# A change to a kernel

A Trainium2 kernel in raw Bass. Each change is traced through the code before it is run; then its result is given, and at the end why.

## The inputs

From the reference program:

~~~python
kernel_name = 'mk_gnn_resnorm_d2_gnn_r8_248d2e'
~~~

The reference program's inputs, by name, type and shape:

~~~text
x: float32 [6250, 256]
src: int32 [200000]
dst: int32 [200000]
edge_type_6: int32 [200000]
edge_type_64: int32 [200000]
L0_gnn_query_emb: float32 [256]
L0_gnn_Wq: float32 [256, 256]
L0_gnn_bq: float32 [256]
L0_gnn_Wk: float32 [256, 256]
L0_gnn_bk: float32 [256]
L0_gnn_Wv: float32 [256, 256]
L0_gnn_bv: float32 [256]
L0_gnn_rel_w: float32 [64, 64]
L0_gnn_Wo: float32 [256, 256]
L0_gnn_bo: float32 [256]
L0_gnn_gamma: float32 [256]
L0_gnn_beta: float32 [256]
L1_gnn_W: float32 [6, 256, 256]
L1_gnn_b: float32 [6, 256]
L1_gnn_in_proj_w: float32 [768, 256]
L1_gnn_in_proj_b: float32 [768]
L1_gnn_attn_out_w: float32 [256, 256]
L1_gnn_attn_out_b: float32 [256]
L1_gnn_proj_w: float32 [256, 256]
L1_gnn_proj_b: float32 [256]
~~~

## The kernel

This version passes the check below. Parts that the changes do not touch are left out, as marked.

~~~python
from contextlib import ExitStack
import concourse.bass as bass
from concourse import mybir
ALU = mybir.AluOpType
ACT = mybir.ActivationFunctionType
AXX = mybir.AxisListType.X
F32 = mybir.dt.float32
BF16 = mybir.dt.bfloat16
I32 = mybir.dt.int32
U16 = mybir.dt.uint16
P = 128
N = 6250
E = 200000
D = 256
H = 4
HD = D // H
R6 = 6
# ... lines 18 to 23 stand in the diff
NB = -(-N // P)
# ... lines 25 to 33 stand in the diff
SBW = 12
UN = 250
NU = N // UN
NW = NU * SBW
# ... lines 38 to 44 left out
G0, G1 = -(-K0 // P), -(-(K1 + 24) // P)
# ... lines 46 to 53 left out
    def sb(self, name, shape, dt=F32):
        return self.ctx.enter_context(self.nc.sbuf_tensor(f"{self.tag}_{name}", shape, dt))
    def ps(self, name, shape, dt=F32):
        return self.ctx.enter_context(self.nc.psum_tensor(f"{self.tag}_{name}", shape, dt))
    def sem(self, name):
        if not self.give_back:
            return self.ctx.enter_context(self.nc.semaphore(f"{self.tag}_{name}"))
        self.sems.append(self.nc.alloc_semaphore(f"{self.tag}_{name}"))
        return self.sems[-1]
# ... lines 63 to 65 left out
class Count:
    def __init__(self, sem):
        self.sem, self.n = sem, 0
    def up(self, ins):
        self.n += 1
        ins.then_inc(self.sem, 1)
        return self.n
def past(i, n):
    return not isinstance(i, int) or i >= n
# ... lines 75 to 81 stand in the diff
        ends = s.sb("ends", [P, NW], U16)
        before = s.sb("before", [P, NW], I32)
        slot = s.sb("slot", [P, NW], I32)
        ubase = s.sb("ubase", [1, NU, 2], I32)
# ... lines 86 to 89 left out
        whole = s.sb("whole", [P, NU])
# ... lines 91 to 95 left out
        of_unit = s.sb("of_unit", [NU, 3, SBW])
# ... lines 97 to 103 stand in the diff
        junk = s.sb("junk", [P, 512])
        pcol_i = s.sb("pcol_i", [P, 1], I32)
# ... lines 106 to 113 left out
        diag = [s.sb(f"diag{i}", [P, 4, P]) for i in range(2)]
        srow = s.sb("srow", [P, GB1 * P])
# ... lines 116 to 124 left out
        rng = [s.sb(f"rng{L}", [P, G1]) for L in range(2)]
# ... lines 126 to 144 stand in the diff
        kv = [s.sb(f"kv{i}", [P, KV]) for i in range(2)]
        qs = [s.sb(f"qs{i}", [P, 4, 2, 2, WQ]) for i in range(2)]
        rt = [s.sb(f"rt{i}", [R64, 4, P]) for i in range(2)]
        p_b = s.ps("pb", [P, 512])
        p_rows = s.ps("prows", [P, 512])
        p_t = s.ps("pt", [P, 512])
# ... lines 151 to 157 stand in the diff
        pe = Count(s.sem("pe_done"))
        gathered = [s.sem(f"gathered{i}") for i in range(GB0 + GB1)]
        rows_in = [s.sem(f"rows_in{i}") for i in range(G0)]
        rows0_out = s.sem("rows0_out")
        tables_out = s.sem("tables_out")
        w_in = s.sem("w_in")
        x_zero = s.sem("x_zero")
        x_in = [s.sem(f"x_in{i}") for i in range(2)]
# ... lines 166 to 170 left out
        kv_done = s.sem("kv_done")
# ... lines 172 to 174 left out
        out_q = [s.sem(f"out_q{i}") for i in range(2)]
# ... lines 176 to 182 stand in the diff
        NR = (NQ, NW)
# ... lines 184 to 186 left out
        def each(eng, body):
            body(0, 0, True, P)
            body(1, 1, True, P)
            with eng.Fori(1, NB // 2 - 1) as k:
                body(k * 2, 0, False, P)
                body(k * 2 + 1, 1, False, P)
            body(NB - 3, 0, False, P)
            body(NB - 2, 1, False, P)
            body(NB - 1, 0, False, N - (NB - 1) * P)
# ... lines 196 to 198 left out
        with nc.Block() as block:
            @block.vector
            def _(eng):
                v = nc.vector
                def link(ins):
                    eng.wait_ge(dve.sem, dve.up(ins))
                    return dve.n
# ... lines 206 to 228 left out
                def starts(L):
                    for g in range(GB[L]):
                        at = L * GB0 + g
                        eng.wait_ge(gathered[at], 16)
                        link(v.tensor_copy(found[:, :], found_i[:, at, :]))
                        link(v.tensor_scalar(junk[:, :], found[:, :], bounds[:, L, g:g + 1], 0.0,
                                             ALU.is_lt, ALU.add, accum_out=cnt2[:, L, g:g + 1]))
                    link(v.scalar_tensor_tensor(start[:, L, 0:GB[L]], crow[:, L, 0:GB[L]], 512.0, cnt2[:, L, 0:GB[L]],
                                                ALU.mult, ALU.add))
                    plan["starts", L] = diagonals(L, start[:, L, :], 0, GB[L])
# ... lines 239 to 245 stand in the diff
                                         ALU.logical_shift_right))
# ... lines 247 to 329 left out
                def layer1_lists():
# ... lines 331 to 338 left out
                    plan["lists1"] = link(v.tensor_tensor(keep[:, 1:G1 * P], rngrow[:, 1:G1 * P],
# ... lines 340 to 349 stand in the diff
                        link(v.scalar_tensor_tensor(rf[:, 0, :], rf[:, 0, :], float(R6), rf[:, 2, :],
                                                    ALU.mult, ALU.add))
# ... lines 352 to 359 stand in the diff
                        link(v.tensor_copy(dst[:, P * g:P * g + P], p_rows[:, P * k:P * k + P]))
                    plan["taken", L, g] = dve.n
                def all_rows(L):
                    for g in range(GK[L]):
                        make_rows(L, g)
# ... lines 365 to 372 stand in the diff
                plan["ident"] = link(v.tensor_scalar(t.ident[:, :], t.iota[:, 0:P], t.col[:, 0:1], None, ALU.is_equal))
# ... lines 374 to 380 left out
                link(v.tensor_copy(heads[:, :], p_b[:, 0:HEADS]))
# ... lines 382 to 391 stand in the diff
                ranges(0)
# ... lines 393 to 401 left out
            def _(eng):
                eng.iota(pcol_i[:, :], [[0, 1]], base=0, channel_multiplier=1).then_inc(iota_done, 2)
# ... lines 404 to 427 stand in the diff
                        if g >= G0:
# ... lines 429 to 450 stand in the diff
                                         start=True, stop=True))
                    for L in range(2):
# ... lines 453 to 459 left out
                        if 0 <= at < GK[L]:
                            eng.wait_ge(dve.sem, plan["rows", L, at])
# ... lines 462 to 471 stand in the diff
                    eng.wait_ge(x_in[par], (i // 2) * 16 + 16)
# ... lines 473 to 477 left out
                def tile(i):
# ... lines 479 to 485 left out
                    for k in range(2):
                        for c in range(2):
                            mm = eng.matmul(p_q[:, P * k:P * k + P], w[:, c, 2 * D + P * k:2 * D + P * k + P],
# ... lines 489 to 495 stand in the diff
                    mm.then_inc(kv_ps, 1)
                    of_tables(2 * i + 1)
# ... lines 498 to 503 stand in the diff
                            rel[:, :], qs[par][:, :, k, :, :], start=True, stop=True)
                    mm.then_inc(r_ps, 1)
                assert ROWS[1] + G1 <= 2 * NB
# ... lines 507 to 513 stand in the diff
            @block.scalar
# ... lines 515 to 529 stand in the diff
# ... lines 530 to 533 left out
                def tile(i, par, first, rows):
# ... lines 535 to 538 left out
                    for k in range(2):
                        for e in range(2):
                            rows_ = slice(HD * e, HD * e + HD)
                            act(qs[par][rows_, :, k, e, :],
                                p_q[rows_, P * k:P * k + P].rearrange("p (w n) -> p w n", w=4),
                                ACT.Identity, bias=bq8[rows_, k:k + 1], scale=0.125).then_inc(q_done, 1)
                    if another(i):
                        enhance(i + 1, 1 - par)
# ... lines 547 to 558 stand in the diff
                    act(rt[par][:, :, :].rearrange("p w c -> p (w c)"), p_r[par][0:R64, :],
                        ACT.Copy).then_inc(rt_done, 1)
# ... lines 561 to 567 stand in the diff
                    eng.wait_ge(out_r[par], 16 * ((NB + 1 - par) // 2))
            @block.sync
# ... lines 570 to 583 stand in the diff
                    if rows < P:
                        eng.wait_ge(x_zero, 1)
                    eng.dma_start(x[par][0:rows, :], a["x"][bass.ds(i * P, rows), :]).then_inc(x_in[par], 16)
# ... lines 587 to 611 stand in the diff
                eng.wait_ge(rows0_out, 32)
                eng.wait_ge(tables_out, 16 * 7)
def attend_phase(nc, a, t):
    with ExitStack() as ctx:
        s = Scope(nc, ctx, "at", give_back=True)
        CH = 4
        GN = K0 // CH
        U = 8
# ... lines 620 to 626 stand in the diff
        row = [s.sb(f"row{i}", [P, 2 * CH * C0], BF16) for i in range(4)]
# ... lines 628 to 641 left out
        p_k = [s.ps(f"p_k{i}", [P, 512]) for i in range(2)]
# ... lines 643 to 649 left out
        row_in = [s.sem(f"row_in{i}") for i in range(4)]
# ... lines 651 to 667 left out
        cleared = s.sem("cleared")
        setup = s.sem("setup")
# ... lines 670 to 681 left out
        with nc.Block() as block:
            @block.gpsimd
            def _(eng):
                def gather(u, j, m):
# ... lines 686 to 690 left out
                    if past(u, U):
                        eng.wait_ge(o_ps, (u - U) * 2 + 2)
                        eng.sem_inc(t.pool_on, 1)
# ... lines 694 to 700 stand in the diff
            @block.sync
            def _(eng):
                eng.dma_start(bk[:, :], a["L0_gnn_bk"].rearrange("(k p) -> p k", p=P),
                              allow_slow_non_contiguous=True).then_inc(bk_in, 16)
                eng.sem_inc(stored, 1)
                def load(w, b, free):
                    if past(w, 4):
                        eng.wait_ge(rec_in, w * 8)
                    if free is not None:
                        eng.wait_ge(s_ps, free)
                    eng.dma_start(rec[:, b:b + 4, 0:P], t.q0[bass.ds(w * P, 4 * P), :].rearrange("(w p) c -> p w c", p=P)
                                  ).then_inc(rec_in, 16)
                    eng.dma_start(rec[0:R64, b:b + 4, P:2 * P],
                                  t.r0[bass.ds(w * R64, 4 * R64), :].rearrange("(w p) c -> p w c", p=R64)
                                  ).then_inc(rec_in, 16)
# ... lines 716 to 721 left out
                def values(of, w, n, top_value, low=0):
                    return nc.values_load_multi_w_load_instructions(
                        of[0:1, bass.ds(w, n)], engines=[mybir.EngineType.SP], min_val=low, max_val=top_value,
                        skip_runtime_bounds_check_because=why)[1]
# ... lines 726 to 734 left out
                def update_constants():
# ... lines 736 to 742 left out
                    eng.dma_start(t.bv[:, :], a["L0_gnn_bv"].rearrange("(k p) -> p k", p=P),
                                  allow_slow_non_contiguous=True).then_inc(t.uw_in, 16)
                    eng.dma_start(t.br[:, :], a["L1_gnn_b"].rearrange("r o -> (r o)").partition_broadcast(P)
# ... lines 746 to 755 stand in the diff
# ... lines 756 to 768 left out
            def _(eng):
                def turn_keys(u, j):
                    eng.wait_ge(kv_in[j], (u - j) * 8 + 64)
                    for k, taken in enumerate((kt_low, kt_high)):
# ... lines 773 to 779 stand in the diff
# ... lines 780 to 797 left out
                def weigh(u, j):
                    eng.wait_ge(pt_done, u + 1)
                    for b in range(2):
                        if past(u, 1):
                            eng.wait_ge(acc_done, u * CH - CH + 2 * b + 2)
                        for c in range(2 * b, 2 * b + 2):
# ... lines 804 to 810 stand in the diff
                        turn_shares(u - BEHIND, (j - BEHIND) % U)
                    if exists(u + 1) and exists(u) and not (isinstance(u, int) and u + 1 == GN):
                        turn_keys(u + 1, (j + 1) % U)
                    if exists(u):
# ... lines 815 to 821 stand in the diff
            def _(eng):
                act = nc.scalar.activation
                def load_rows(n, b):
# ... lines 825 to 832 stand in the diff
# ... lines 833 to 886 left out
            def _(eng):
                v = nc.vector
                def set_rows(m, part):
                    v.tensor_copy(idx[:, 4 * CH * part:4 * CH * part + 4 * CH], t.src0[:, bass.ds(m * 2 * CH, 4 * CH)]
                                  ).then_inc(idx_set, 1)
# ... lines 892 to 935 left out
                def group(u, j, m):
# ... lines 937 to 949 left out
# ... lines 950 to 955 stand in the diff
                eng.wait_ge(setup, 2)
                v.tensor_scalar(mask[:, :], t.iota[:, 0:WQ], col64[:, 0:1], -BIG, ALU.not_equal, ALU.mult
                                ).then_inc(setup, 1)
# ... lines 959 to 962 left out
                ins.then_inc(cleared, 1)
                v.memset(acc[:, ACCS - 1, :], 0.0).then_inc(cleared, 1)
# ... lines 965 to 973 stand in the diff
                run(eng, group)
def update_phase(nc, a, t):
# ... lines 976 to 988 stand in the diff
        rden = s.sb("rden", [P, H])
        own = s.sb("own", [P, D])
        mean = s.sb("mean", [P, D])
# ... lines 992 to 1009 left out
        p_r = [s.ps(f"pr{i}", [P, 512]) for i in range(3)]
        w_in, x_in = t.uw_in, t.ux_in
# ... lines 1012 to 1014 left out
        row_step = s.sem("row_step")
# ... lines 1016 to 1026 left out
        def each(eng, body):
            for j in range(3 * R):
                body(j, j % R, j // R, P)
            with eng.Fori(3, NB // R) as k:
                for j in range(R):
                    body(k * R + j, j, k, P)
            body(NB - 1, 0, NB // R, N - (NB - 1) * P)
        assert NB % R == 1
        with nc.Block() as block:
            @block.sync
            def _(eng):
# ... lines 1038 to 1046 left out
                def tile(i, b, k, rows):
# ... lines 1048 to 1052 left out
                    if rows < P:
# ... lines 1054 to 1070 stand in the diff
                each(eng, tile)
# ... lines 1072 to 1079 left out
            def _(eng):
                tt = nc.gpsimd.tensor_tensor
                def affine(i, b):
# ... lines 1083 to 1092 left out
                        eng.wait_ge(x1_done, (i - R) * 2 + 2)
# ... lines 1094 to 1100 stand in the diff
                    if past(i, 1):
                        affine(i - 1, (b - 1) % R)
                eng.wait_ge(w_in, 16 * 8)
# ... lines 1104 to 1155 left out
            def _(eng):
# ... lines 1157 to 1186 left out
                copy_rows(NB - 1, (NB - 1) % R)
# ... lines 1188 to 1199 stand in the diff
                    v.tensor_tensor(den[:, :].rearrange("p (k e) -> p k e", k=2), mass,
                                    none[:, :].rearrange("p (k e) -> p k e", k=2), ALU.add).then_inc(row_step, 1)
                    yield
                    eng.wait_ge(row_step, i * 5 + 2)
                    v.reciprocal(rden[:, :], den[:, :]).then_inc(row_step, 1)
# ... lines 1205 to 1213 stand in the diff
                    if past(i, 1):
                        eng.wait_ge(turned, i)
                    v.tensor_tensor(msg[:, :], mean[:, :], own[:, :], ALU.add).then_inc(msg_done, 1)
# ... lines 1217 to 1296 left out
def relate_mix_phase(nc, a, out, t):
    with ExitStack() as ctx:
        s = Scope(nc, ctx, "rm")
        SN = SBW * WN
        SR = SBW * WR
        QP = 4 * WR
        HH = SN // 2
# ... lines 1304 to 1306 left out
        BANKS, XR, OR, AR, IR = 3, 25, 15, 25, 75
        src = s.sb("src", [P, G1 * P], I32)
        row = s.sb("row", [P, G1 * P])
        keep = s.sb("keep", [P, G1 * P])
        need = s.sb("need", [1, G1 * P // 5], U16)
        ends = s.sb("ends", [1, NW], U16)
        slot = s.sb("slot", [1, NW], I32)
        ubase = s.sb("ubase", [1, 2 * NU], I32)
# ... lines 1315 to 1342 left out
        rden = [s.sb(f"rden{i}", [WR, H]) for i in range(4)]
        gd = [s.sb(f"gd{i}", [WR, H, WN]) for i in range(4)]
        gt = [s.sb(f"gt{i}", [WR, GT]) for i in range(2)]
        srow = s.sb("srow", [WR, SBW, D])
# ... lines 1347 to 1365 left out
        x_in = [s.sem(f"x_in{i}") for i in range(XR // 5)]
        hot = s.sem("hot")
        summed = s.sem("summed")
# ... lines 1369 to 1371 left out
        w_in = s.sem("w_in")
# ... lines 1373 to 1410 left out
        def each(eng, turn):
            for r in range(LEAD):
                turn(0, r, None, r - (LEAD - SBW))
            frame(turn, 0)
            with eng.Fori(1, NU - 2) as i:
                frame(turn, i)
            frame(turn, NU - 2)
            frame(turn, NU - 1)
# ... lines 1419 to 1776 left out
                def set_rows(k, n):
                    v_.tensor_copy(idx[:, 25 * n % IR:25 * n % IR + 25], src[:, bass.ds(k * CHUNKS + n * 25, 25)]
                                   ).then_inc(idx_set, 1)
                    if past(k * 3 + n, 3):
                        eng.wait_ge(hot, k * 15 + n * 5 - 10)
                    v_.tensor_copy(rw[:, 25 * n % IR:25 * n % IR + 25], row[:, bass.ds(k * CHUNKS + n * 25, 25)]
                                   ).then_inc(rw_set, 1)
# ... lines 1784 to 1920 left out
def resnorm_gnn(nc, a, out):
# ... lines 1922 to 1929 stand in the diff
        t.q0 = nc.dram_tensor("q0", [NQ * P, P], F32, kind="Internal").ap()
        t.r0 = nc.dram_tensor("r0", [NQ * R64, P], F32, kind="Internal").ap()
        t.tables1 = [nc.dram_tensor(f"tables1_{k}", [P if k < 3 else 1, width], dt, kind="Internal").ap()
                     for k, (dt, width) in enumerate(((I32, G1 * P), (F32, G1 * P), (F32, G1 * P), (U16, G1 * P),
                                                      (U16, NW), (I32, NW), (I32, 2 * NU)))]
# ... lines 1935 to 1940 left out
        t.ident = s.sb("ident", [P, P])
        t.ident_b = s.sb("ident_b", [P, P], BF16)
        t.ones = s.sb("ones", [P, P])
# ... lines 1944 to 1949 left out
            t.fresh0 = s0.sb("fresh0", [P, 2 * G0 * P])
# ... lines 1951 to 1988 left out
~~~

## The check

Each version is built for the chip and then run in the instruction-level simulator with its race detector on. The run must end, and the outputs must be finite and agree with the reference within bounds. A version can fail by a data race, a semaphore race, a deadlock, NaN or inf, wrong values, a read of memory that it has not written, or a refusal by the build. The simulator fills memory that was never written with NaN and refuses most reads of bytes that still belong to an earlier tile. The race detector takes semaphore waits and drains, with what follows from them, as order. Queue order serves between TensorE's matmuls and transposes, except in the row-tile case below; on another engine it does not order a compute instruction's write after an earlier compute instruction's read, whatever the distance. It also counts as data races, when nothing orders them, two engines on one PSUM bank and 32-partition quadrant, reads included; two matmuls from different row tiles of one tiling mode into one bank and quadrant; and two Pool instructions in which different Q7 cores both read or both write the same 16 partitions, the cores being counted from each operand's start partition. A wait on an engine's compute instruction covers its earlier compute instructions. Most reads of SBUF or PSUM bytes last written under another tensor's name are refused, padding included.

## Change 1, to the kernel above

~~~diff
--- before.py
+++ after.py
@@ -18,6 +18,9 @@
 R64 = 64
 EPAD = 392 * 512
 HEADS = -(-E // 512)
+PADS = 64
+PADW = (EPAD - E) // PADS
+assert PADS * PADW == EPAD - E
 FAR = 1 << 20
 BIG = float(2 ** 100)
 EPS = 1e-5
@@ -25,9 +28,14 @@
 C0 = 128
 WQ = 32
 NQ = NB * P // WQ
+EP = 125
+EW = E // EP
+assert EP * EW == E
 K0 = -(-(E // C0 + NQ + 1) // 8) * 8
 VP = 2 * HD + 1
-KV = D + 2 * VP
+KV = 2 * D
+KVW = KV + 32
+VAT, KAT = (15, 400), 144
 RING = 16
 WN = 21
 WR = WN * R6
@@ -75,7 +83,10 @@
 def prepare_phase(nc, a, t):
     with ExitStack() as ctx:
         s = Scope(nc, ctx, "pre", give_back=True)
-        src1 = s.sb("src1", [P, G1 * P], I32)
+        shared = s.sb("shared", [P, EW * 4], I32)
+        src1 = shared[:, 0:G1 * P]
+        win_i = shared[0:1, G1 * P:G1 * P + G0 * P]
+        rload_i = shared[0:1, G1 * P + G0 * P:G1 * P + 2 * G0 * P]
         row1 = s.sb("row1", [P, G1 * P])
         keep = s.sb("keep", [P, G1 * P])
         need = s.sb("need", [P, G1 * P], U16)
@@ -97,7 +108,8 @@
         spread = s.sb("spread", [NU, NU, SBW])
         sorted_start = s.sb("sorted_start", [P, NW])
         base = s.sb("base", [P, NW + 1])
-        pad_i = s.sb("pad_i", [2, EPAD - E], I32)
+        pad_d = s.sb("pad_d", [PADS, PADW], I32)
+        pad_e = s.sb("pad_e", [PADS, PADW, 4], I32)
         heads_i = s.sb("heads_i", [1, HEADS], I32)
         heads_r = s.sb("heads_r", [1, HEADS])
         heads = s.sb("heads", [P, HEADS])
@@ -126,19 +138,19 @@
         e0f = s.sb("e0f", [P, G1])
         e0i = [s.sb(f"e0i{L}", [P, G1], I32) for L in range(2)]
         rngneg = [s.sb(f"rngneg{L}", [P, G1]) for L in range(2)]
-        rows_i = s.sb("rows_i", [P, G0, 3, P], I32)
+        rows_i = s.sb("rows_i", [P, G0, P, 4], I32)
+        plain = rows_i[:, :, :, :].rearrange("p g e k -> p (g e k)")[0:EP, 0:4 * EW].rearrange("p (k e) -> p k e", k=4)
+        joined = shared[0:EP, :].rearrange("p (e k) -> p e k", k=4)
         rows_f = [s.sb(f"rows_f{i}", [P, 3, P]) for i in range(2)]
         rows_b = s.sb("rows_b", [P, G0, 2, C0], BF16)
         rngrow = s.sb("rngrow", [P, G1 * P + 1])
-        win = s.sb("win", [1, G0 * P])
-        win_i = s.sb("win_i", [1, G0 * P], I32)
-        rload_i = s.sb("rload_i", [1, G0 * P], I32)
+        win = row1[0:1, 0:G0 * P]
         w = s.sb("w", [P, 2, 3 * D])
         bqcol = s.sb("bqcol", [P, 2])
         bq8 = s.sb("bq8", [P, 2])
         qcol = s.sb("qcol", [P, 2])
         qcol01 = s.sb("qcol01", [P, 2])
-        relc = s.sb("relc", [P, R64])
+        relr = s.sb("relr", [R64, 2, HD])
         rel = s.sb("rel", [P, R64])
         x = [s.sb(f"x{i}", [P, D]) for i in range(2)]
         enh = [s.sb(f"enh{i}", [P, 2, P]) for i in range(2)]
@@ -151,7 +163,12 @@
         p_q = s.ps("pq", [P, 512])
         p_kv = [s.ps(f"pkv{i}", [P, 512]) for i in range(2)]
         p_r = [s.ps(f"pr{i}", [P, 512]) for i in range(2)]
-        arrays_padded = s.sem("arrays_padded")
+        dst_padded = s.sem("dst_padded")
+        arrays_in = s.sem("arrays_in")
+        joined_done = s.sem("joined_done")
+        edges_out = s.sem("edges_out")
+        rel_ps = s.sem("rel_ps")
+        rel_done = s.sem("rel_done")
         heads_in = s.sem("heads_in")
         iota_done = s.sem("iota_done")
         dve = Count(s.sem("dve_done"))
@@ -176,7 +193,7 @@
         out_r = [s.sem(f"out_r{i}") for i in range(2)]
         setup = s.sem("setup")
         W_LOADS = 6 + 1 + 1 + 2
-        names = ("src", "dst", "edge_type_6", "edge_type_64")
+        names = ("edge_type_64", "src", "dst", "edge_type_6")
         plan = {}
         GK = (G0, G1)
         GB = (GB0, GB1)
@@ -239,7 +256,7 @@
                 def tile_counts(L):
                     nr, cs = NR[L], CS[L]
                     product()
-                    link(v.tensor_copy(srow[:, 0:P * GB[L]], p_b[:, 0:P * GB[L]]))
+                    link(v.tensor_copy(srow[:, 0:P * GB[L]], (p_b, p_rows)[L][:, 0:P * GB[L]]))
                     link(v.tensor_tensor(tiles[:, 0:nr], srow[:, 1:nr + 1], srow[:, 0:nr], ALU.subtract))
                     link(v.tensor_scalar(num_i[:, 0:nr], tiles[:, 0:nr], float(cs - 1), None, ALU.add))
                     link(v.tensor_scalar(shr_i[:, 0:nr], num_i[:, 0:nr], cs.bit_length() - 1, None,
@@ -340,10 +357,11 @@
                                                           rngrow[:, 0:G1 * P - 1], ALU.is_equal))
                 def make_rows(L, g):
                     rf = rows_f[g % 2]
-                    eng.wait_ge(rows_in[g % G0], 48 * (1 + L + g // G0))
-                    link(v.tensor_copy(rf[:, :, :], rows_i[:, g % G0, :, :]))
+                    eng.wait_ge(rows_in[g % G0], 16 * (1 + L + g // G0))
+                    link(v.tensor_copy(rf[:, :, :].rearrange("p k e -> p e k"), rows_i[:, g % G0, :, L:L + 3]))
                     plan["read", L, g] = dve.n
-                    link(v.tensor_scalar(rf[:, 1, :], rf[:, 1, :], rngneg[L][:, g:g + 1], None, ALU.add))
+                    dst = rf[:, 2 - L, :]
+                    link(v.tensor_scalar(dst, dst, rngneg[L][:, g:g + 1], None, ALU.add))
                     if L == 1:
                         link(v.scalar_tensor_tensor(rf[:, 1, :], rf[:, 1, :], float(R6), rf[:, 2, :],
                                                     ALU.mult, ALU.add))
@@ -352,8 +370,8 @@
                         plan["rows", L, g] = dve.n
                     else:
                         plan["rows", L, g] = dve.n
-                        link(v.tensor_scalar(rf[:, 1, :], rf[:, 1, :], float(WQ), None, ALU.min))
-                        plan["rows_b"] = link(v.tensor_copy(rows_b[:, g, :, :], rf[:, 1:3, :]))
+                        link(v.tensor_scalar(dst, dst, float(WQ), None, ALU.min))
+                        plan["rows_b"] = link(v.tensor_copy(rows_b[:, g, :, :], rf[:, 0:3:2, :]))
                 def take_rows(L, g):
                     product()
                     for dst, k in ((t.src0, 0),) if L == 0 else ((src1, 0), (row1, 1)):
@@ -365,8 +383,9 @@
                         if g:
                             take_rows(L, g - 1)
                     take_rows(L, GK[L] - 1)
-                link(v.memset(pad_i[:, :], 0))
-                plan["pad0"] = link(v.memset(pad_i[0:1, :], FAR))
+                plan["pad_d"] = link(v.memset(pad_d[:, :], FAR))
+                link(v.memset(pad_e[:, :, :], 0))
+                plan["pad_e"] = link(v.memset(pad_e[:, :, 2:3], FAR))
                 eng.wait_ge(iota_done, 4)
                 link(v.tensor_copy(t.col[:, :], pcol_i[:, :]))
                 link(v.tensor_copy(t.iota[:, :], t.iota_i[:, :]))
@@ -382,10 +401,11 @@
                 look_up(0)
                 look_up(1)
                 starts(0)
+                starts(1)
                 tile_counts(0)
                 first_edges(0)
-                starts(1)
                 tile_counts(1)
+                eng.wait_ge(edges_out, 32)
                 sort_units()
                 first_edges(1)
                 row_bases(0)
@@ -404,24 +424,26 @@
                 eng.iota(t.iota_i[:, :], [[1, IW]], base=0, channel_multiplier=0).then_inc(iota_done, 2)
                 for par in range(2):
                     eng.memset(qs[par][:, :, :, :, :], 0.0).then_inc(setup, 1)
-                    eng.memset(kv[par][:, :], 1.0).then_inc(setup, 1)
                 eng.wait_ge(w_in, 16 * W_LOADS)
                 tsc = nc.gpsimd.tensor_scalar
                 tsc(qcol01[:, :], qcol[:, :], 0.1, None, ALU.mult).then_inc(setup, 1)
                 tsc(bq8[:, :], bqcol[:, :], 0.125, None, ALU.mult).then_inc(setup, 1)
-                tsc(rel[:, :], relc[:, :], 0.2, None, ALU.mult).then_inc(setup, 1)
-                eng.memset(t.fresh0[:, :], 0.0).then_inc(iota_done, 1)
-                eng.wait_ge(iota_done, 5)
-                eng.memset(t.fresh0[:, 0:1], -2.0 * BIG).then_inc(iota_done, 1)
-                eng.wait_ge(arrays_padded, 16 * 8)
+                eng.wait_ge(dst_padded, 32)
                 for L in range(2):
                     eng.wait_ge(dve.sem, plan["crow", L])
                     for g in range(GB[L]):
                         eng.indirect_dma_start(
                             out=found_i[:, L * GB0 + g, :], out_offset=None,
-                            in_=t.pads["dst"].rearrange("(r c) -> r c", c=512),
+                            in_=t.pad_dst.rearrange("(r c) -> r c", c=512),
                             in_offset=bass.IndirectOffsetOnAxis(ap=crow_i[:, L, g:g + 1], axis=0),
                         ).then_inc(gathered[L * GB0 + g], 16)
+                for k in range(4):
+                    eng.wait_ge(arrays_in, 16 * 4)
+                    eng.tensor_copy(joined[:, :, k], plain[:, k, :]).then_inc(joined_done, 1)
+                eng.memset(t.fresh0[:, :], 0.0).then_inc(iota_done, 1)
+                eng.wait_ge(iota_done, 5)
+                eng.memset(t.fresh0[:, 0:1], -2.0 * BIG).then_inc(iota_done, 1)
+                eng.wait_ge(edges_out, 32)
                 for L in range(2):
                     eng.wait_ge(dve.sem, plan["e0", L])
                     for g in range(GK[L]):
@@ -429,22 +451,20 @@
                             eng.wait_ge(dve.sem, plan["read", 1, g - G0])
                         elif L:
                             eng.wait_ge(dve.sem, plan["read", 0, g])
-                        for k, name in enumerate(("src", "dst", ("edge_type_64", "edge_type_6")[L])):
-                            eng.indirect_dma_start(
-                                out=rows_i[:, g % G0, k, :], out_offset=None,
-                                in_=t.pads[name].rearrange("(r c) -> r c", c=1),
-                                in_offset=bass.IndirectOffsetOnAxis(ap=e0i[L][:, g:g + 1], axis=0),
-                            ).then_inc(rows_in[g % G0], 16)
+                        eng.indirect_dma_start(
+                            out=rows_i[:, g % G0, :, :].rearrange("p e k -> p (e k)"), out_offset=None,
+                            in_=t.edges, in_offset=bass.IndirectOffsetOnAxis(ap=e0i[L][:, g:g + 1], axis=0),
+                        ).then_inc(rows_in[g % G0], 16)
                 eng.wait_ge(x_turned, NB - 2)
                 eng.memset(x[0][:, :], 0.0).then_inc(x_zero, 1)
             @block.tensor
             def _(eng):
-                STARTS, SPREAD, RANGES, ROWS = (6, 18), 22, (36, 63), (46, 72)
+                STARTS, SPREAD, RANGES, ROWS = (9, 10), 23, (36, 66), (47, 75)
                 def of_tables(n):
                     for L in range(2):
                         if n == STARTS[L]:
                             eng.wait_ge(dve.sem, plan["starts", L])
-                            summed(L, GB[L])
+                            summed(L, GB[L], (p_b, p_rows)[L])
                     if SPREAD <= n < SPREAD + 3:
                         eng.wait_ge(dve.sem, plan["spread", n - SPREAD])
                         pe.up(eng.matmul(p_b[:, 0:NW], t.ones[0:NU, :], spread[:, :, :].rearrange("p u x -> p (u x)"),
@@ -462,10 +482,10 @@
                             if at:
                                 eng.wait_ge(dve.sem, plan["taken", L, at - 1])
                             for k in range(1 + L):
-                                mm = eng.transpose(p_rows[:, P * k:P * k + P], rows_f[at % 2][:, k, :], t.ident[:, :])
+                                mm = eng.transpose(p_rows[:, P * k:P * k + P], rows_f[at % 2][:, 1 - L + k, :], t.ident[:, :])
                             pe.up(mm)
-                def summed(d, many):
-                    pe.up(eng.matmul(p_b[:, 0:P * many], t.ones[:, :], diag[d][:, 0:many, :].rearrange("p g c -> p (g c)"),
+                def summed(d, many, to=p_b):
+                    pe.up(eng.matmul(to[:, 0:P * many], t.ones[:, :], diag[d][:, 0:many, :].rearrange("p g c -> p (g c)"),
                                      start=True, stop=True))
                 def turn(i):
                     par = i % 2
@@ -489,7 +509,7 @@
                                             enh[par][:, c, :], start=(c == 0), stop=(c == 1))
                     mm.then_inc(q_ps, 1)
                     if i >= 2:
-                        eng.wait_ge(kv_done, i * 3 - 3)
+                        eng.wait_ge(kv_done, i - 1)
                     for k in range(2):
                         mm = eng.matmul(p_kv[par][:, :], enh[par][:, k, :], w[:, k, 0:2 * D],
                                         start=(k == 0), stop=(k == 1))
@@ -498,6 +518,8 @@
                     eng.wait_ge(q_done, i * 4 + 4)
                     if i >= 2:
                         eng.wait_ge(rt_done, i - 1)
+                    else:
+                        eng.wait_ge(rel_done, 1)
                     for k in range(2):
                         mm = eng.matmul(
                             p_r[par][0:R64, :].rearrange("p (w h n) -> p w h n", w=4, h=H)[:, :, 2 * k:2 * k + 2, :],
@@ -507,7 +529,9 @@
                 eng.wait_ge(dve.sem, plan["heads_r"])
                 pe.up(eng.matmul(p_b[:, 0:HEADS], t.ones[0:1, :], heads_r[:, :], start=True, stop=True))
                 eng.wait_ge(w_in, 16 * W_LOADS)
-                eng.wait_ge(setup, 7)
+                eng.transpose(p_r[0][:, 0:R64], relr[:, :, :].rearrange("t e d -> t (e d)"), t.ident[0:R64, 0:R64]
+                              ).then_inc(rel_ps, 1)
+                eng.wait_ge(setup, 4)
                 turn(0)
                 for i in range(NB):
                     tile(i)
@@ -515,15 +539,17 @@
             def _(eng):
                 act = nc.scalar.activation
                 for k in range(2):
-                    for j, name in enumerate(("L0_gnn_Wk", "L0_gnn_Wv", "L0_gnn_Wq")):
-                        eng.dma_start(w[:, k, D * j:D * j + D], a[name][P * k:P * k + P, :]).then_inc(w_in, 16)
+                    rows = slice(P * k, P * k + P)
+                    eng.dma_start(w[:, k, 2 * D:3 * D], a["L0_gnn_Wq"][rows, :]).then_inc(w_in, 16)
+                    eng.dma_start(w[:, k, P:P + D], a["L0_gnn_Wk"][rows, :]).then_inc(w_in, 16)
+                    eng.dma_start(w[:, k, 0:2 * D].rearrange("p (b c) -> p b c", c=P)[:, 0:4:3, :],
+                                  a["L0_gnn_Wv"][rows, :].rearrange("p (b c) -> p b c", c=P)).then_inc(w_in, 16)
                 eng.dma_start(bqcol[:, :], a["L0_gnn_bq"].rearrange("(k p) -> p k", p=P),
                               allow_slow_non_contiguous=True).then_inc(w_in, 16)
                 eng.dma_start(qcol[:, :], a["L0_gnn_query_emb"].rearrange("(k p) -> p k", p=P),
                               allow_slow_non_contiguous=True).then_inc(w_in, 16)
                 for e in range(2):
-                    eng.dma_start(relc[HD * e:HD * e + HD, :], a["L0_gnn_rel_w"].rearrange("t d -> d t"),
-                                  allow_slow_non_contiguous=True).then_inc(w_in, 16)
+                    eng.dma_start(relr[:, e, :], a["L0_gnn_rel_w"]).then_inc(w_in, 16)
                 def enhance(i, par):
                     eng.wait_ge(x_turned, i + 1)
                     if past(i, 2):
@@ -547,12 +573,7 @@
                     eng.wait_ge(kv_ps, i + 1)
                     if not first:
                         eng.wait_ge(out_kv[par], (i - par) * 8)
-                    act(kv[par][:, 0:D], p_kv[par][:, 0:D], ACT.Copy).then_inc(kv_done, 1)
-                    for e in range(2):
-                        at = (HD + 1) * e
-                        act(kv[par][:, D:KV].rearrange("p (k c) -> p k c", k=2)[:, :, at:at + HD],
-                            p_kv[par][:, D:2 * D].rearrange("p (k c) -> p k c", k=2)[:, :, HD * e:HD * e + HD],
-                            ACT.Copy).then_inc(kv_done, 1)
+                    act(kv[par][:, :], p_kv[par][:, :], ACT.Copy).then_inc(kv_done, 1)
                     eng.wait_ge(r_ps, i + 1)
                     if not first:
                         eng.wait_ge(out_r[par], (i - par) * 8)
@@ -561,7 +582,9 @@
                     eng.wait_ge(rt_done, i + 1)
                     eng.dma_start(t.r0[bass.ds(i * 4 * R64, 4 * R64), :].rearrange("(w p) c -> p w c", p=R64),
                                   rt[par][:, :, :]).then_inc(out_r[par], 16)
-                eng.wait_ge(setup, 7)
+                eng.wait_ge(rel_ps, 1)
+                act(rel[:, :], p_r[0][:, 0:R64], ACT.Copy, scale=0.2).then_inc(rel_done, 1)
+                eng.wait_ge(setup, 4)
                 enhance(0, 0)
                 each(eng, tile)
                 for par in range(2):
@@ -570,14 +593,10 @@
             def _(eng):
                 eng.dma_start(heads_i[:, :], a["dst"].rearrange("(o e) -> o e", o=1)[:, 0:E:512],
                               allow_slow_non_contiguous=True).then_inc(heads_in, 16)
-                for name in names:
-                    eng.dma_start(t.pads[name][0:E].rearrange("(p f) -> p f", p=160),
-                                  a[name].rearrange("(p f) -> p f", p=160)).then_inc(arrays_padded, 16)
-                eng.wait_ge(dve.sem, plan["pad0"])
-                for name in names:
-                    k = 0 if name == "dst" else 1
-                    eng.dma_start(t.pads[name][E:EPAD].rearrange("(o e) -> o e", o=1),
-                                  pad_i[k:k + 1, :]).then_inc(arrays_padded, 16)
+                eng.dma_start(t.pad_dst[0:E].rearrange("(p f) -> p f", p=160),
+                              a["dst"].rearrange("(p f) -> p f", p=160)).then_inc(dst_padded, 16)
+                eng.wait_ge(dve.sem, plan["pad_d"])
+                eng.dma_start(t.pad_dst[E:EPAD].rearrange("(p f) -> p f", p=PADS), pad_d[:, :]).then_inc(dst_padded, 16)
                 def load(i, par, first, rows):
                     if not first:
                         eng.wait_ge(x_turned, i - 1)
@@ -587,25 +606,47 @@
                     if past(i, 2):
                         store(i - 2, par)
                 def store(i, par):
-                    eng.wait_ge(kv_done, i * 3 + 3)
+                    eng.wait_ge(kv_done, i + 1)
                     eng.sem_inc(t.sp_on, 1)
                     eng.dma_start(t.kv[bass.ds(i * P, P), :], kv[par][:, :]).then_inc(out_kv[par], 16)
                     eng.wait_ge(q_done, i * 4 + 4)
                     eng.sem_inc(t.sp_on, 1)
                     eng.dma_start(t.q0[bass.ds(i * 4 * P, 4 * P), :].rearrange("(w p) c -> p w c", p=P),
                                   qs[par][:, :, :, :, :].rearrange("p w k e n -> p w (k e n)")).then_inc(out_q[par], 16)
-                each(eng, load)
+                def join_edges():
+                    for k, name in enumerate(names):
+                        eng.dma_start(plain[:, k, :], a[name].rearrange("(p e) -> p e", p=EP)).then_inc(arrays_in, 16)
+                    eng.wait_ge(dve.sem, plan["pad_e"])
+                    eng.dma_start(t.edges[E:EPAD, :].rearrange("(p e) k -> p (e k)", p=PADS),
+                                  pad_e[:, :, :].rearrange("p e k -> p (e k)")).then_inc(edges_out, 16)
+                def store_tables():
+                    eng.wait_ge(dve.sem, plan["rows_b"])
+                    for k in range(2):
+                        eng.dma_start(t.rows0[k, :].rearrange("(g p e) -> p g e", p=P, e=C0),
+                                      rows_b[:, :, k, :]).then_inc(rows0_out, 16)
+                    eng.wait_ge(dve.sem, plan["taken", 1, G1 - 1])
+                    for k, of in enumerate((src1, row1, keep, need, ends, slot)):
+                        rows = P if k < 3 else 1
+                        eng.dma_start(t.tables1[k][0:rows, :], of[0:rows, :]).then_inc(tables_out, 16)
+                    eng.dma_start(t.tables1[6][:, :], ubase[:, :, :].rearrange("p u e -> p (u e)")
+                                  ).then_inc(tables_out, 16)
+                load(0, 0, True, P)
+                load(1, 1, True, P)
+                join_edges()
+                for i in range(2, 6):
+                    load(i, i % 2, False, P)
+                eng.wait_ge(joined_done, 4)
+                eng.dma_start(t.edges[0:E, :].rearrange("(p e) k -> p (e k)", p=EP), shared[0:EP, :]
+                              ).then_inc(edges_out, 16)
+                with eng.Fori(3, NB // 2 - 1) as k:
+                    load(k * 2, 0, False, P)
+                    load(k * 2 + 1, 1, False, P)
+                load(NB - 3, 0, False, P)
+                store_tables()
+                load(NB - 2, 1, False, P)
+                load(NB - 1, 0, False, N - (NB - 1) * P)
                 store(NB - 2, 1)
                 store(NB - 1, 0)
-                eng.wait_ge(dve.sem, plan["rows_b"])
-                for k in range(2):
-                    eng.dma_start(t.rows0[k, :].rearrange("(g p e) -> p g e", p=P, e=C0),
-                                  rows_b[:, :, k, :]).then_inc(rows0_out, 16)
-                eng.wait_ge(dve.sem, plan["taken", 1, G1 - 1])
-                for k, of in enumerate((src1, row1, keep, need, ends, slot)):
-                    rows = P if k < 3 else 1
-                    eng.dma_start(t.tables1[k][0:rows, :], of[0:rows, :]).then_inc(tables_out, 16)
-                eng.dma_start(t.tables1[6][:, :], ubase[:, :, :].rearrange("p u e -> p (u e)")).then_inc(tables_out, 16)
                 for par in range(2):
                     eng.wait_ge(out_kv[par], 16 * ((NB + 1 - par) // 2))
                     eng.wait_ge(out_q[par], 16 * ((NB + 1 - par) // 2))
@@ -620,7 +661,7 @@
         VE = 2 * HD + 1
         BEHIND, OUT = 2, 12
         FLOOR = -float(2 ** 90)
-        kv = [s.sb(f"kv{i}", [P, CH, KV]) for i in range(U)]
+        kv = [s.sb(f"kv{i}", [P, CH, KVW]) for i in range(U)]
         idx = s.sb("idx", [P, U * CH], I32)
         rec = s.sb("rec", [P, RING, 2 * P])
         own = s.sb("own", [P, 2 * CH, 2 * P])
@@ -694,7 +735,7 @@
                     for c in range(CH):
                         o = CH * j + c
                         eng.indirect_dma_start(
-                            out=kv[j][:, c, :], out_offset=None, in_=t.kv,
+                            out=kv[j][:, c, 16:16 + KV], out_offset=None, in_=t.kv,
                             in_offset=bass.IndirectOffsetOnAxis(ap=idx[:, o:o + 1], axis=0),
                         ).then_inc(kv_in[j], 16)
                 run(eng, gather)
@@ -746,10 +787,9 @@
                                   ).then_inc(t.uw_in, 16)
                 def update_rows(i):
                     eng.dma_start(t.ux[i][:, :], a["x"][P * i:P * i + P, :]).then_inc(t.ux_in[i], 16)
-                    for e in range(2):
-                        eng.dma_start(t.uvown[i][:, :].rearrange("p (k c) -> p k c", k=2)[:, :, HD * e:HD * e + HD],
-                                      t.kv[P * i:P * i + P, D:KV].rearrange("p (k c) -> p k c", k=2)
-                                      [:, :, (HD + 1) * e:(HD + 1) * e + HD]).then_inc(t.ux_in[i], 16)
+                    eng.dma_start(t.uvown[i][:, :].rearrange("p (b c) -> p b c", c=P),
+                                  t.kv[P * i:P * i + P, :].rearrange("p (b c) -> p b c", c=P)[:, 0:4:3, :]
+                                  ).then_inc(t.ux_in[i], 16)
                 for w in range(0, RING, 4):
                     turn(w, w)
                 update_constants()
@@ -773,7 +813,7 @@
                         if past(u, 1):
                             eng.wait_ge(taken, u)
                         for c in range(CH):
-                            mm = eng.transpose(p_k[k][:, c * P:c * P + P], kv[j][:, c, P * k:P * k + P], t.ident[:, :])
+                            mm = eng.transpose(p_k[k][:, c * P:c * P + P], kv[j][:, c, KAT + P * k:KAT + P * k + P], t.ident[:, :])
                         mm.then_inc(k_ps, 1)
                 def scores(u, j):
                     eng.wait_ge(kt_low, u + 1)
@@ -804,7 +844,7 @@
                             for k in range(2):
                                 mm = eng.matmul(p_o[b][64 * k:64 * k + 64, VE * (c % 2):VE * (c % 2) + VE],
                                                 pt[j % 2][:, c, 64 * k:64 * k + 64],
-                                                kv[j][:, c, D + VE * k:D + VE * k + VE], start=True, stop=True)
+                                                kv[j][:, c, VAT[k]:VAT[k] + VE], start=True, stop=True)
                         mm.then_inc(o_ps, 1)
                 def group(u, j, m):
                     if past(u, BEHIND):
@@ -815,7 +855,7 @@
                         scores(u, j)
                     if past(u, BEHIND):
                         weigh(u - BEHIND, (j - BEHIND) % U)
-                eng.wait_ge(cleared, 5)
+                eng.wait_ge(cleared, 6)
                 turn_keys(0, 0)
                 run(eng, group)
             @block.scalar
@@ -825,8 +865,8 @@
                     if past(n, 4):
                         eng.wait_ge(hot_done, (n - 3) * 2)
                     at = bass.ds(n * 2 * CH * C0, 2 * CH * C0)
-                    eng.dma_start(row[b][0:R64, :], t.rows0[1, at].partition_broadcast(R64)).then_inc(row_in[b], 16)
-                    eng.dma_start(row[b][R64:P, :], t.rows0[0, at].partition_broadcast(P - R64)).then_inc(row_in[b], 16)
+                    eng.dma_start(row[b][0:R64, :], t.rows0[0, at].partition_broadcast(R64)).then_inc(row_in[b], 16)
+                    eng.dma_start(row[b][R64:P, :], t.rows0[1, at].partition_broadcast(P - R64)).then_inc(row_in[b], 16)
                 def take_keys(u, j):
                     eng.wait_ge(k_ps, u * 2 + 2)
                     act(kt[j % 2][:, 1, :, :].rearrange("p c e -> p (c e)"), p_k[1][:, :], ACT.Identity, bias=bk[:, 1:2]
@@ -950,6 +990,8 @@
                     if merging:
                         for c in range(CH):
                             merge(old, (j - BEHIND) % U, c)
+                for b in range(2):
+                    set_rows(2 * b, b)
                 v.tensor_scalar(half[:, :], t.col[:, 0:1], float(R64), float(-R64), ALU.is_ge, ALU.mult).then_inc(setup, 1)
                 eng.wait_ge(setup, 1)
                 v.tensor_tensor(col64[:, :], half[:, :], t.col[:, 0:1], ALU.add).then_inc(setup, 1)
@@ -965,9 +1007,11 @@
                 v.memset(top[1][:, CH - 1, 1:2], 0.0).then_inc(cleared, 1)
                 for b in range(2):
                     v.memset(cmax[b][:, :, 0], -8.0 * BIG).then_inc(cleared, 1)
-                for b in range(2):
-                    set_rows(2 * b, b)
-                eng.wait_ge(cleared, 5)
+                for i in range(U):
+                    v.memset(kv[i][:, :, VAT[0]:VAT[0] + 1], 1.0)
+                    ins = v.memset(kv[i][:, :, VAT[1] + VE - 1:VAT[1] + VE], 1.0)
+                ins.then_inc(cleared, 1)
+                eng.wait_ge(cleared, 6)
                 eng.wait_ge(bk_in, 16)
                 one_hots(0, 0)
                 take_keys(0, 0)
@@ -976,13 +1020,13 @@
     with ExitStack() as ctx:
         s = Scope(nc, ctx, "up")
         R = 3
-        VW = H * (HD + 1)
+        MASS, VALUES = 3 * VP - 1, (2 * VP - 1, VP + HD)
         wo, gamma, beta, bo, bv, wr, br = t.wo, t.gamma, t.beta, t.bo, t.bv, t.wr, t.br
         x, vown = t.ux, t.uvown
         assert len(x) == R
         eps = s.sb("eps", [P, 1])
         zero = s.sb("zero", [P, D])
-        sums = [s.sb(f"sums{i}", [P, 2 * (VP + 3)]) for i in range(R)]
+        sums = [s.sb(f"sums{i}", [P, 2 * MASS]) for i in range(R)]
         xb = [s.sb(f"xb{i}", [P, D]) for i in range(R)]
         none = s.sb("none", [P, H])
         den = s.sb("den", [P, H])
@@ -1054,17 +1098,11 @@
                         eng.wait_ge(zeroed, 3)
                     if past(i, R):
                         eng.dma_start(x[b][0:rows, :], a["x"][bass.ds(i * P, rows), :]).then_inc(x_in[b], 16)
-                    for e in range(2):
-                        at = (VP + HD) * e
-                        eng.dma_start(
-                            sums[b][:, :].rearrange("n (k c) -> n k c", k=2)[:, :, (HD + 1) * e:(HD + 1) * e + HD + 1],
-                            t.sums0[bass.ds(i * P, P), :].rearrange("n (k c) -> n k c", k=2)[:, :, at:at + HD + 1]
-                        ).then_inc(x_in[b], 16)
+                    eng.dma_start(sums[b][:, 0:H * VP], t.sums0[bass.ds(i * P, P), :]).then_inc(x_in[b], 16)
                     if past(i, R):
-                        for e in range(2):
-                            eng.dma_start(vown[b][:, :].rearrange("p (k c) -> p k c", k=2)[:, :, HD * e:HD * e + HD],
-                                          t.kv[bass.ds(i * P, P), D:KV].rearrange("p (k c) -> p k c", k=2)
-                                          [:, :, (HD + 1) * e:(HD + 1) * e + HD]).then_inc(x_in[b], 16)
+                        eng.dma_start(vown[b][:, :].rearrange("p (b c) -> p b c", c=P),
+                                      t.kv[bass.ds(i * P, P), :].rearrange("p (b c) -> p b c", c=P)[:, 0:4:3, :]
+                                      ).then_inc(x_in[b], 16)
                         store(i - R, b)
                     if past(i, STORE):
                         store_rows(i - STORE, b)
@@ -1094,7 +1132,7 @@
                     eng.wait_ge(outer_step, i * 3 + 2)
                     tt(z2[b][:, :], yb[:, :], x[b][:, :], ALU.add).then_inc(outer_step, 1)
                 def tile(i, b, k, rows):
-                    eng.wait_ge(x_in[b], k * 80 + 80)
+                    eng.wait_ge(x_in[b], k * 48 + 48)
                     if past(i, R):
                         eng.wait_ge(z_done, i - R + 1)
                     tt(xb[b][:, :], x[b][:, :], bo[:, :], ALU.add).then_inc(xb_done, 1)
@@ -1188,12 +1226,15 @@
             @block.vector
             def _(eng):
                 v = nc.vector
+                def values(b):
+                    whole = sums[b][:, :]
+                    return bass.AP(tensor=whole.tensor, offset=whole.offset + 1,
+                                   ap=[[2 * MASS, P], [VALUES[0], 2], [VALUES[1], 2], [1, HD]])
                 def mean_row(i, b, k):
-                    by_pair = sums[b][:, :].rearrange("p (k c) -> p k c", k=2)
-                    mass = by_pair[:, :, HD:HD + 2]
+                    mass = sums[b][:, :].rearrange("p (k c) -> p k c", k=2)[:, :, 0:VP + 1:VP]
                     if past(i, 1):
                         eng.wait_ge(msg_done, i)
-                    eng.wait_ge(x_in[b], k * 80 + 80)
+                    eng.wait_ge(x_in[b], k * 48 + 48)
                     v.tensor_scalar(none[:, :].rearrange("p (k e) -> p k e", k=2), mass, 0.5, None, ALU.is_lt).then_inc(row_step, 1)
                     yield
                     eng.wait_ge(row_step, i * 5 + 1)
@@ -1205,9 +1246,9 @@
                     v.tensor_scalar(own[:, :], vown[b][:, :], none[:, 0:1], None, ALU.mult).then_inc(row_step, 1)
                     yield
                     eng.wait_ge(row_step, i * 5 + 3)
-                    v.tensor_tensor(mean[:, :].rearrange("p (h d) -> p h d", h=H),
-                                    sums[b][:, :].rearrange("p (h c) -> p h c", h=H)[:, :, 0:HD],
-                                    rden[:, :].unsqueeze(2).to_broadcast([P, H, HD]), ALU.mult).then_inc(row_step, 1)
+                    v.tensor_tensor(mean[:, :].rearrange("p (k e d) -> p k e d", k=2, e=2), values(b),
+                                    rden[:, :].rearrange("p (k e) -> p k e", k=2).unsqueeze(3).to_broadcast([P, 2, 2, HD]),
+                                    ALU.mult).then_inc(row_step, 1)
                     yield
                     eng.wait_ge(row_step, i * 5 + 5)
                     eng.wait_ge(row_step, i * 5 + 4)
@@ -1922,8 +1963,8 @@
     with ExitStack() as ctx:
         s = Scope(nc, ctx, "g")
         t = Tensors()
-        t.pads = {n: nc.dram_tensor(f"pad_{n}", [EPAD], I32, kind="Internal").ap()
-                  for n in ("src", "dst", "edge_type_6", "edge_type_64")}
+        t.pad_dst = nc.dram_tensor("pad_dst", [EPAD], I32, kind="Internal").ap()
+        t.edges = nc.dram_tensor("edges", [EPAD, 4], I32, kind="Internal").ap()
         t.kv = nc.dram_tensor("kv_rows", [NB * P, KV], F32, kind="Internal").ap()
         t.rows0 = nc.dram_tensor("rows0", [2, G0 * P * C0], BF16, kind="Internal").ap()
         t.sums0 = nc.dram_tensor("sums0", [NQ * WQ, H * VP], F32, kind="Internal").ap()
~~~

### Trace

1. Hunks in order.
- Constants: PADS=64, PADW=11, EP=125, EW=1600; KV is 512, KVW 544, VAT, KAT.
- Prepare buffers: `shared` [P,6400] holds src1, win_i and rload_i; `win` sits in row1; pad_d, pad_e; rows_i becomes [P,14,128,4] with view `plain`; relr.
- Semaphores dst_padded, arrays_in, joined_done, edges_out, rel_ps, rel_done; new `names` order.
- Vector: tile_counts reads p_b or p_rows; make_rows takes new columns; starts(1) moves up; wait on edges_out.
- Pool: setup drops to 4, joined copies, one gather per row group.
- Tensor: new schedule, rel transpose, kv_done at one per tile.
- Scalar: weight layout, rel copy, one kv copy.
- Sync: join_edges, peeled loads, store_tables moved.
- Attend: kv offsets, ones columns, `cleared` 6, swapped rows0, set_rows earlier.
- Update: sums width 772, x_in 48, hand-built AP. DRAM: pad_dst, edges.

2. Sizes. NB=49, NQ=196, K0=1760, G0=14. K1's line is left out; 1875 would fit the 25- and 75-wide chunks and give G1=15. `win_i` and `rload_i` then end at 1920+3584=5504, below 6400. `plain` needs 6400 of 7168 words. Prepare grows by 17920+7168 bytes for shared and rows_i and loses 21504+2816 for the window rows and pad_i, so growth is near 1 KiB. Attend grows 30*4*4*8=3840 bytes and update 6096. Neither total can be formed from printed lines.

3. Do the joined edges race? Sync fills `plain[:, k, :]` with arrays_in to 64. Pool waits `arrays_in, 16 * 4`, copies each k to `joined[:, :, k]`, joined_done reaches 4. Sync waits 4, then stores `shared[0:EP, :]`. edges_out reaches 32 only with pad and body both landed. Pool waits 32 before gathering over rows_i, which implies its copies have finished reading. Vector waits 32 before sort_units, so writes of src1 follow the store's read. The window code is left out; its place after that wait cannot be checked. Values are below 2^24, so the Pool copy is exact.

4. Does the gather address correctly? Index e0 on axis 0 of [EPAD,4] starts at 4*e0 and fills 512 words, 128 edges. Column order is et64, src, dst, et6. L=0 takes 0:3, dst in rf[2]; L=1 takes 1:4, dst in rf[1]; `rf[:, 2 - L, :]` matches. Transposes take `1 - L + k`: src at 1 for L=0, src and row at 0 and 1 for L=1. rows_b is et64, dst, and load_rows is swapped to match: rows0[0] to partitions 0:64. The pad gives FAR in column 2, zero elsewhere. rows_in: g=0 waits 16, then 32 for L=1; g=14 reuses slot 0 and waits 48. All agree.

5. Can PSUM banks clash? At n=9 TensorE writes p_b, at n=10 p_rows. Vector may read p_b at that moment, a different bank. p_b is next written at n=23 after plan["spread"], behind both tile_counts; p_rows at n=47 after plan["rows", 0, 0]. The rel transpose writes p_r[0][:, 0:64]; ScalarE waits rel_ps 1, copies and raises rel_done; tiles 0 and 1 wait rel_done before their p_r matmuls. relr arrives under w_in 160, ten loads of 16. The identity is made above the heads product; the line that sets plan["heads_r"] is left out, but the heads matmul needs it before the `heads` copy.

6. Can sync deadlock at its new waits? For i=2..5, load(5) stores tile 3, needing n up to 6; the first table step is n=9. Middle trips k=3..22 cover loads 6..45. store_tables follows load(46) and store(44). It needs taken(1,14), transposed at n=75+14=89, tile 44. Tile 44 needs x up to 45 and store(42), all issued. For G1 up to 17 the last n is 91, in tile 45, also reachable. x_zero comes later and needs x_turned 47, with x 46 already loaded.

7. Counts. setup: two memsets and two scalars make 4, and both waiters use 4. kv_done is one per tile: TensorE waits i-1 before reusing p_kv, sync waits i+1 before storing. iota_done 4 can only be the two iotas, since 5 follows on the same Pool queue after the edge copies.

8. Is the kv layout consistent? Wv goes to blocks 0 and 3, Wk to columns 128:384. In attend, the row lands at 16:528; keys start at 16+128=144=KAT. Pair 0 reads 15:144 with a one at 15; pair 1 reads 400:529 with a one at 528. The memsets touch 15 and 528, disjoint from the gather. TensorE waits `cleared, 6`; five earlier increments plus the last one, whose completion covers the sixteen column memsets.

9. Does update pick the right columns? Per head 129 columns: masses at 0, 129, 258+128=386, 387+128=515. View (k, 386) with 0:130:129 gives 0, 129, 386, 515. Values at 1, 129+65=194, 258, 387+64=451; the AP gives 1, 1+193, 1+257, 1+257+193. Partition step 772 equals the row width. Three free dims fit the three-dimension tensor_tensor form. Columns 516:772 are unwritten, and neither view reaches them. x_in adds three DMAs per tile: x, sums, vown; the first three tiles get two in attend and one here, so k*48+48 holds. The full 516 columns of sums0 are now read; its store is left out, but p_o carries all 129 columns of each head.

10. set_rows moved ahead of the setup waits: t.src0 was written in the earlier phase's block, and idx is fresh. The gather waits idx_set in left-out lines. The swapped order adds no writer.

11. No fault follows from printed lines. The riskiest new access is the reuse of `shared` and rows_i for joining; `eng.wait_ge(edges_out, 32)` on Vector and Pool closes it. What remains is the unseen window code and the space totals. The forecast is a pass.

Verdict before the run: it passes the check (chance of passing: 76 in 100).

### Result

The version passed the check. It also gave the right result on a Trainium2 chip.

## Why change 1 passed

A near version failed with a data race:

~~~text
PsumBankConflict: PSUM bank conflict (core 0): DVE READ(pre_pb) and the earlier PE WRITE(pre_pb) both use PSUM bank 0, partitions 0-31, and nothing orders them: the earlier instruction is PE instruction #56 and engine DVE is only synchronized with PE instructions through #53.
Prior Instruction I-1093 :  PE Matmult wait:S[pre_dve_done]>=42 out=[dt.float32@pre_pb_set:[[512, 128], [1, 384]]] in=[dt.float32@pre_diag1_set:[[512, 128], [1, 384]], dt.float32@g_ones_set:[[128, 128], [1, 128]]] start_tensor_calc=True stop_tensor_calc=True tile_size=(128, 128) tile_position=(0, 0)  update:S[pre_pe_done]++1
[cut]
~~~

From that version to this one:

~~~diff
--- before.py
+++ after.py
@@ -257,5 +257,5 @@
                     nr, cs = NR[L], CS[L]
                     product()
-                    link(v.tensor_copy(srow[:, 0:P * GB[L]], p_b[:, 0:P * GB[L]]))
+                    link(v.tensor_copy(srow[:, 0:P * GB[L]], (p_b, p_rows)[L][:, 0:P * GB[L]]))
                     link(v.tensor_tensor(tiles[:, 0:nr], srow[:, 1:nr + 1], srow[:, 0:nr], ALU.subtract))
                     link(v.tensor_scalar(num_i[:, 0:nr], tiles[:, 0:nr], float(cs - 1), None, ALU.add))
@@ -465,5 +465,5 @@
                         if n == STARTS[L]:
                             eng.wait_ge(dve.sem, plan["starts", L])
-                            summed(L, GB[L])
+                            summed(L, GB[L], (p_b, p_rows)[L])
                     if SPREAD <= n < SPREAD + 3:
                         eng.wait_ge(dve.sem, plan["spread", n - SPREAD])
@@ -485,6 +485,6 @@
                                 mm = eng.transpose(p_rows[:, P * k:P * k + P], rows_f[at % 2][:, 1 - L + k, :], t.ident[:, :])
                             pe.up(mm)
-                def summed(d, many):
-                    pe.up(eng.matmul(p_b[:, 0:P * many], t.ones[:, :], diag[d][:, 0:many, :].rearrange("p g c -> p (g c)"),
+                def summed(d, many, to=p_b):
+                    pe.up(eng.matmul(to[:, 0:P * many], t.ones[:, :], diag[d][:, 0:many, :].rearrange("p g c -> p (g c)"),
                                      start=True, stop=True))
                 def turn(i):
~~~

The easiest place to break was the vector order `starts(0)`, `starts(1)`, `tile_counts(0)`. TensorE holds the second sum only at `eng.wait_ge(dve.sem, plan["starts", L])`. In the old order `starts(1)` came after `tile_counts(0)`, so that wait also covered the read of `p_b` into `srow`. With `starts(1)` moved up, the wait is met before that read, and the matmul may write while VectorE reads.

The near version sent both sums to `p_b`. Its message shows this: the matmul on `pre_diag1_set` waits for `pre_dve_done` >= 42 and writes 384 columns of `pre_pb`, while VectorE reads `pre_pb`, synchronized with TensorE only through #53 and not with #56. The reading instruction is not printed; it is likely the copy in `tile_counts(0)`.

Here `summed(L, GB[L], (p_b, p_rows)[L])` and the matching choice in `tile_counts` put the second sum in another PSUM tensor of one full bank. `p_rows` is next written at n=47, behind `plan["rows", 0, 0]`. The deciding rule, two engines on one bank and quadrant unordered, is in the message and in the Trainium skill's PSUM page, which calls it a hardware error.

The trace in hindsight. The forecast was right. Step 5 decided it: the second sum goes to `p_rows` while VectorE may still read `p_b`, and both tensors' next writes come after both `tile_counts`. Step 11 named the reuse of `shared` as the riskiest access, whereas the near version's failure lay in the bank choice that step 5 had closed. Steps 3 and 11 rested on left-out window code, step 2 on unformed space totals and a G1 inferred as 15, step 5 on the unseen line that sets `plan["spread"]`, step 9 on the unseen store of `sums0`, step 10 on unseen `idx_set` waits. The pass settles the space totals and these orders for this build, and the chip gave the right result.

To carry over. When a producer step is moved ahead of a consumer's read, check whether another engine's wait on that producer was also what kept its next write off the PSUM bank being read. If it was, check that the write now has its own bank or its own wait, and that the new bank's later writers are ordered too.
